# Retimed K and V projection steps in the second layer's attention pipeline

A Trainium2 kernel in raw Bass, reviewed for correctness before it was run.

## The reference

~~~python
import numpy as np
import jax
import jax.numpy as jnp
def _softmax(x, axis=-1):
    return jax.nn.softmax(x, axis=axis)
def _gelu(x):
    return jax.nn.gelu(x, approximate=True)
def _silu(x):
    return jax.nn.silu(x)
def _sigmoid(x):
    return jax.nn.sigmoid(x)
def _layernorm(x, axis=-1, eps=1e-05):
    m = jnp.mean(x, axis=axis, keepdims=True)
    v = jnp.var(x, axis=axis, keepdims=True)
    return (x - m) / jnp.sqrt(v + eps)
def _scatter_add(tgt, idx, src, axis=0):
    return tgt.at[idx].add(src)
def _segment_sum(src, seg, n):
    return jax.ops.segment_sum(src, seg, n)
kernel_name = 'mk_flamingo_gated_d2_seqx_r4_f41447'
def setup_inputs(seed: int=0):
    np.random.seed(seed)
    _w = jnp.asarray
    def _rec_inputs():
        import jax
        import jax.numpy as jnp
        _rk = jax.random.key(seed)
        x = -0.0002928 + 1 * jax.random.normal(jax.random.fold_in(_rk, 1), (32, 128, 256), jnp.float32)
        _lenS = 128 - jax.random.randint(jax.random.fold_in(_rk, 7), (32,), 0, max(1, 128 // 4) + 1, jnp.int32)
        _lenS2 = 128 - jax.random.randint(jax.random.fold_in(_rk, 8), (32,), 0, max(1, 128 // 4) + 1, jnp.int32)
        _ctx_1024P = jax.random.normal(jax.random.fold_in(_rk, 11), (32, 16, 256), jnp.float32)
        _ctx_1024c = jax.random.dirichlet(jax.random.fold_in(_rk, 511), 0.3 * jnp.ones((16,), jnp.float32), (32, 128))
        _ctx_1024t = jnp.einsum('bsk,bkd->bsd', _ctx_1024c, _ctx_1024P)
        _ctx_1024t = _ctx_1024t * jax.lax.rsqrt(jnp.mean(jnp.square(_ctx_1024t)) + 1e-12) * 0.953939
        ctx_1024 = -1.39393e-06 + 0.999914 * (_ctx_1024t + 0.3 * jax.random.normal(jax.random.fold_in(_rk, 611), (32, 128, 256), jnp.float32))
        _validS = jnp.arange(128)[None, :] < _lenS[:, None]
        _validS2 = jnp.arange(128)[None, :] < _lenS2[:, None]
        _causal = jnp.tril(jnp.ones((128, 128), dtype=bool))
        mask_BxS2_ik0 = jnp.where(jnp.broadcast_to(_validS2[:, :], (32, 128)), 0, 1).astype(jnp.int32)
        _g = jax.random.normal(jax.random.fold_in(_rk, 9001), (2, 2), jnp.float32)
        _g = jnp.sign(_g) * jnp.maximum(jnp.abs(_g), 1.0) + (_g == 0) * 1.0
        g_xattn = _g[0]
        g_ffn = _g[1]
        return (x, ctx_1024, mask_BxS2_ik0, g_xattn, g_ffn)
    x, ctx_1024, mask_BxS2_ik0, g_xattn, g_ffn = _rec_inputs()
    def _L0_xattn_setup():
        import jax, jax.numpy as jnp
        import numpy as np
        D_MODEL = 256
        N_HEADS = 16
        D_K = D_MODEL // N_HEADS
        def _mha(Q, K, V, W_Q, b_Q, W_K, b_K, W_V, b_V, W_O, b_O):
            B, S, _ = Q.shape
            def proj(x, W, b):
                y = jnp.einsum('bsd,de->bse', x, W) + b
                return y.reshape(B, S, N_HEADS, D_K).transpose(0, 2, 1, 3)
            q = proj(Q, W_Q, b_Q)
            k = proj(K, W_K, b_K)
            v = proj(V, W_V, b_V)
            scores = jnp.einsum('bhqd,bhkd->bhqk', q, k) / jnp.sqrt(jnp.float32(D_K))
            attn = jax.nn.softmax(scores, axis=-1)
            out = jnp.einsum('bhqk,bhkd->bhqd', attn, v)
            out = out.transpose(0, 2, 1, 3).reshape(B, S, D_MODEL)
            return jnp.einsum('bsd,de->bse', out, W_O) + b_O
        key = jax.random.key(seed)
        ks = jax.random.split(key, 11)
        B, S = (2, 512)
        scale = 1.0 / np.sqrt(D_MODEL)
        inp = {'Q': jax.random.normal(ks[0], (B, S, D_MODEL), jnp.float32), 'K': jax.random.normal(ks[1], (B, S, D_MODEL), jnp.float32), 'V': jax.random.normal(ks[2], (B, S, D_MODEL), jnp.float32), 'W_Q': jax.random.normal(ks[3], (D_MODEL, D_MODEL), jnp.float32) * scale, 'b_Q': jnp.zeros((D_MODEL,), jnp.float32), 'W_K': jax.random.normal(ks[4], (D_MODEL, D_MODEL), jnp.float32) * scale, 'b_K': jnp.zeros((D_MODEL,), jnp.float32), 'W_V': jax.random.normal(ks[5], (D_MODEL, D_MODEL), jnp.float32) * scale, 'b_V': jnp.zeros((D_MODEL,), jnp.float32), 'W_O': jax.random.normal(ks[6], (D_MODEL, D_MODEL), jnp.float32) * scale, 'b_O': jnp.zeros((D_MODEL,), jnp.float32)}
        return inp
    _L0_xattn_all = _L0_xattn_setup()
    _L0_xattn_in = {k: v for k, v in _L0_xattn_all.items() if k in ('W_Q', 'b_Q', 'W_K', 'b_K', 'W_V', 'b_V', 'W_O', 'b_O')}
    del _L0_xattn_all
    def _L0_ffn_setup():
        import jax, jax.numpy as jnp
        import numpy as np
        D_MODEL = 256
        D_FF = 1024
        NUM_EXPERTS = 8
        TOP_K = 2
        BATCH = 4
        SEQ = 512
        key = jax.random.key(seed)
        ks = jax.random.split(key, 8)
        s = 0.02
        x = jax.random.normal(ks[0], (BATCH, SEQ, D_MODEL), dtype=jnp.float32)
        router_w = jax.random.normal(ks[1], (D_MODEL, NUM_EXPERTS), dtype=jnp.float32) * s
        router_b = jnp.zeros((NUM_EXPERTS,), dtype=jnp.float32)
        W1 = jax.random.normal(ks[2], (NUM_EXPERTS, D_MODEL, D_FF), dtype=jnp.float32) * s
        b1 = jnp.zeros((NUM_EXPERTS, D_FF), dtype=jnp.float32)
        W2 = jax.random.normal(ks[3], (NUM_EXPERTS, D_FF, D_MODEL), dtype=jnp.float32) * s
        b2 = jnp.zeros((NUM_EXPERTS, D_MODEL), dtype=jnp.float32)
        return {'x': x, 'router_w': router_w, 'router_b': router_b, 'W1': W1, 'b1': b1, 'W2': W2, 'b2': b2}
    _L0_ffn_all = _L0_ffn_setup()
    _L0_ffn_in = {k: v for k, v in _L0_ffn_all.items() if k in ('router_w', 'router_b', 'W1', 'b1', 'W2', 'b2')}
    del _L0_ffn_all
    def _L1_xattn_setup():
        import jax, jax.numpy as jnp
        import numpy as np
        B, S, LATENT, HEADS = (2, 512, 256, 16)
        DEPTH = LATENT // HEADS
        NEG = 1000000000.0
        key = jax.random.key(seed)
        ks = jax.random.split(key, 7)
        scale = 1.0 / np.sqrt(LATENT)
        return {'q': jax.random.normal(ks[0], (B, S, LATENT), jnp.float32), 'k': jax.random.normal(ks[1], (B, S, LATENT), jnp.float32), 'v': jax.random.normal(ks[2], (B, S, LATENT), jnp.float32), 'v_mask': jax.random.randint(ks[3], (B, S), 0, 2, jnp.int32), 'Wq': jax.random.normal(ks[4], (LATENT, LATENT), jnp.float32) * scale, 'Wk': jax.random.normal(ks[5], (LATENT, LATENT), jnp.float32) * scale, 'Wv': jax.random.normal(ks[6], (LATENT, LATENT), jnp.float32) * scale}
    _L1_xattn_all = _L1_xattn_setup()
    _L1_xattn_in = {k: v for k, v in _L1_xattn_all.items() if k in ('Wq', 'Wk', 'Wv')}
    del _L1_xattn_all
    def _L1_ffn_setup():
        import jax, jax.numpy as jnp
        import numpy as np
        JITTER_EPS = 0.01
        NEG_INF = -jnp.inf
        def sparsemixer_eval(scores, jitter_eps):
            m1 = jnp.max(scores, axis=-1, keepdims=True)
            ind1 = jnp.argmax(scores, axis=-1)
            factor1 = jnp.maximum(jnp.abs(scores), m1)
            mask1 = jax.lax.stop_gradient((m1 - scores) / factor1 > 2.0 * jitter_eps)
            gates1 = jax.nn.softmax(jnp.where(mask1, NEG_INF, scores), axis=-1)
            mult1 = jnp.take_along_axis(gates1, ind1[:, None], axis=-1)[:, 0]
            E = scores.shape[-1]
            onehot1 = ind1[:, None] == jnp.arange(E)[None, :]
            masked_scores = jnp.where(onehot1, NEG_INF, scores)
            m2 = jnp.max(masked_scores, axis=-1, keepdims=True)
            ind2 = jnp.argmax(masked_scores, axis=-1)
            factor2 = jnp.maximum(jnp.abs(scores), m2)
            mask2 = jax.lax.stop_gradient((m2 - scores) / factor2 > 2.0 * jitter_eps)
            gates2 = jax.nn.softmax(jnp.where(mask2, NEG_INF, masked_scores), axis=-1)
            mult2 = jnp.take_along_axis(gates2, ind2[:, None], axis=-1)[:, 0]
            multiplier = jnp.stack([mult1, mult2], axis=-1)
            selected = jnp.stack([ind1, ind2], axis=-1)
            return (multiplier, selected)
        key = jax.random.key(seed)
        k0, k1, k2, k3, k4 = jax.random.split(key, 5)
        B, S, H, F, E = (2, 256, 256, 512, 8)
        scale = 0.02
        return {'hidden_states': jax.random.normal(k0, (B, S, H), dtype=jnp.float32), 'router_w': jax.random.normal(k1, (E, H), dtype=jnp.float32) * scale, 'w_gate': jax.random.normal(k2, (E, F, H), dtype=jnp.float32) * scale, 'w_up': jax.random.normal(k3, (E, F, H), dtype=jnp.float32) * scale, 'w_down': jax.random.normal(k4, (E, H, F), dtype=jnp.float32) * scale}
    _L1_ffn_all = _L1_ffn_setup()
    _L1_ffn_in = {k: v for k, v in _L1_ffn_all.items() if k in ('router_w', 'w_gate', 'w_up', 'w_down')}
    del _L1_ffn_all
    return {'x': x, 'ctx_1024': ctx_1024, 'mask_BxS2_ik0': mask_BxS2_ik0, 'g_xattn': g_xattn, 'g_ffn': g_ffn, 'L0_xattn_W_Q': _L0_xattn_in['W_Q'], 'L0_xattn_b_Q': _L0_xattn_in['b_Q'], 'L0_xattn_W_K': _L0_xattn_in['W_K'], 'L0_xattn_b_K': _L0_xattn_in['b_K'], 'L0_xattn_W_V': _L0_xattn_in['W_V'], 'L0_xattn_b_V': _L0_xattn_in['b_V'], 'L0_xattn_W_O': _L0_xattn_in['W_O'], 'L0_xattn_b_O': _L0_xattn_in['b_O'], 'L0_ffn_router_w': _L0_ffn_in['router_w'], 'L0_ffn_router_b': _L0_ffn_in['router_b'], 'L0_ffn_W1': _L0_ffn_in['W1'], 'L0_ffn_b1': _L0_ffn_in['b1'], 'L0_ffn_W2': _L0_ffn_in['W2'], 'L0_ffn_b2': _L0_ffn_in['b2'], 'L1_xattn_Wq': _L1_xattn_in['Wq'], 'L1_xattn_Wk': _L1_xattn_in['Wk'], 'L1_xattn_Wv': _L1_xattn_in['Wv'], 'L1_ffn_router_w': _L1_ffn_in['router_w'], 'L1_ffn_w_gate': _L1_ffn_in['w_gate'], 'L1_ffn_w_up': _L1_ffn_in['w_up'], 'L1_ffn_w_down': _L1_ffn_in['w_down']}
def reference(x, ctx_1024, mask_BxS2_ik0, g_xattn, g_ffn, L0_xattn_W_Q, L0_xattn_b_Q, L0_xattn_W_K, L0_xattn_b_K, L0_xattn_W_V, L0_xattn_b_V, L0_xattn_W_O, L0_xattn_b_O, L0_ffn_router_w, L0_ffn_router_b, L0_ffn_W1, L0_ffn_b1, L0_ffn_W2, L0_ffn_b2, L1_xattn_Wq, L1_xattn_Wk, L1_xattn_Wv, L1_ffn_router_w, L1_ffn_w_gate, L1_ffn_w_up, L1_ffn_w_down):
    import jax
    import jax.numpy as jnp
    def _L0_xattn_ref(Q, K, V, W_Q, b_Q, W_K, b_K, W_V, b_V, W_O, b_O):
        import jax, jax.numpy as jnp
        import numpy as np
        D_MODEL = 256
        N_HEADS = 16
        D_K = D_MODEL // N_HEADS
        def _mha(Q, K, V, W_Q, b_Q, W_K, b_K, W_V, b_V, W_O, b_O):
            B, S, _ = Q.shape
            def proj(x, W, b):
                y = jnp.einsum('bsd,de->bse', x, W) + b
                return y.reshape(B, S, N_HEADS, D_K).transpose(0, 2, 1, 3)
            q = proj(Q, W_Q, b_Q)
            k = proj(K, W_K, b_K)
            v = proj(V, W_V, b_V)
            scores = jnp.einsum('bhqd,bhkd->bhqk', q, k) / jnp.sqrt(jnp.float32(D_K))
            attn = jax.nn.softmax(scores, axis=-1)
            out = jnp.einsum('bhqk,bhkd->bhqd', attn, v)
            out = out.transpose(0, 2, 1, 3).reshape(B, S, D_MODEL)
            return jnp.einsum('bsd,de->bse', out, W_O) + b_O
        return _mha(Q, K, V, W_Q, b_Q, W_K, b_K, W_V, b_V, W_O, b_O)
    def _L0_ffn_ref(x, router_w, router_b, W1, b1, W2, b2):
        import jax, jax.numpy as jnp
        import numpy as np
        D_MODEL = 256
        D_FF = 1024
        NUM_EXPERTS = 8
        TOP_K = 2
        BATCH = 4
        SEQ = 512
        logits = jnp.einsum('bsd,de->bse', x, router_w) + router_b
        topk_scores, topk_idx = jax.lax.top_k(logits, TOP_K)
        topk_gates = jax.nn.softmax(topk_scores, axis=-1)
        onehot = jax.nn.one_hot(topk_idx, NUM_EXPERTS, dtype=x.dtype)
        combine = jnp.einsum('bsk,bske->bse', topk_gates, onehot)
        combine_e = jnp.moveaxis(combine, -1, 0)
        def expert_step(acc, params):
            w1, bb1, w2, bb2, c = params
            h = jax.nn.relu(jnp.einsum('bsd,df->bsf', x, w1) + bb1)
            y = jnp.einsum('bsf,fd->bsd', h, w2) + bb2
            return (acc + y * c[..., None], None)
        out, _ = jax.lax.scan(expert_step, jnp.zeros_like(x), (W1, b1, W2, b2, combine_e))
        return out
    def _L1_xattn_ref(q, k, v, v_mask, Wq, Wk, Wv):
        import jax, jax.numpy as jnp
        import numpy as np
        B, S, LATENT, HEADS = (2, 512, 256, 16)
        DEPTH = LATENT // HEADS
        NEG = 1000000000.0
        b, sq, _ = q.shape
        sk = k.shape[1]
        wq = (q @ Wq).reshape(b, sq, HEADS, DEPTH).transpose(0, 2, 1, 3)
        wk = (k @ Wk).reshape(b, sk, HEADS, DEPTH).transpose(0, 2, 1, 3)
        wv = (v @ Wv).reshape(b, sk, HEADS, DEPTH).transpose(0, 2, 1, 3)
        scores = jnp.einsum('bhqd,bhkd->bhqk', wq, wk) / jnp.sqrt(jnp.asarray(DEPTH, jnp.float32))
        vm = v_mask.astype(jnp.float32)[:, None, None, :]
        scores = scores - (1.0 - vm) * NEG
        causal = (1.0 - jnp.tril(jnp.ones((sq, sk), jnp.float32))) * NEG
        scores = scores - causal[None, None, :, :]
        probs = jax.nn.softmax(scores, axis=-1)
        out = jnp.einsum('bhqk,bhkd->bhqd', probs, wv)
        return out.transpose(0, 2, 1, 3).reshape(b, sq, LATENT)
    def _L1_ffn_ref(hidden_states, router_w, w_gate, w_up, w_down):
        import jax, jax.numpy as jnp
        import numpy as np
        JITTER_EPS = 0.01
        NEG_INF = -jnp.inf
        def sparsemixer_eval(scores, jitter_eps):
            m1 = jnp.max(scores, axis=-1, keepdims=True)
            ind1 = jnp.argmax(scores, axis=-1)
            factor1 = jnp.maximum(jnp.abs(scores), m1)
            mask1 = jax.lax.stop_gradient((m1 - scores) / factor1 > 2.0 * jitter_eps)
            gates1 = jax.nn.softmax(jnp.where(mask1, NEG_INF, scores), axis=-1)
            mult1 = jnp.take_along_axis(gates1, ind1[:, None], axis=-1)[:, 0]
            E = scores.shape[-1]
            onehot1 = ind1[:, None] == jnp.arange(E)[None, :]
            masked_scores = jnp.where(onehot1, NEG_INF, scores)
            m2 = jnp.max(masked_scores, axis=-1, keepdims=True)
            ind2 = jnp.argmax(masked_scores, axis=-1)
            factor2 = jnp.maximum(jnp.abs(scores), m2)
            mask2 = jax.lax.stop_gradient((m2 - scores) / factor2 > 2.0 * jitter_eps)
            gates2 = jax.nn.softmax(jnp.where(mask2, NEG_INF, masked_scores), axis=-1)
            mult2 = jnp.take_along_axis(gates2, ind2[:, None], axis=-1)[:, 0]
            multiplier = jnp.stack([mult1, mult2], axis=-1)
            selected = jnp.stack([ind1, ind2], axis=-1)
            return (multiplier, selected)
        B, S, H = hidden_states.shape
        E = router_w.shape[0]
        x = hidden_states.reshape(-1, H)
        T = x.shape[0]
        logits = x @ router_w.T
        routing_weights, selected = sparsemixer_eval(logits, JITTER_EPS)
        tok = jnp.arange(T)
        dense_w = jnp.zeros((T, E), dtype=x.dtype)
        dense_w = dense_w.at[tok, selected[:, 0]].add(routing_weights[:, 0])
        dense_w = dense_w.at[tok, selected[:, 1]].add(routing_weights[:, 1])
        out = jnp.zeros_like(x)
        for e in range(E):
            h = jax.nn.silu(x @ w_gate[e].T) * (x @ w_up[e].T)
            out = out + dense_w[:, e:e + 1] * (h @ w_down[e].T)
        return out.reshape(B, S, H)
    x = x + jnp.tanh(g_xattn[0]) * _L0_xattn_ref(_layernorm(x, axis=-1), ctx_1024, ctx_1024, L0_xattn_W_Q, L0_xattn_b_Q, L0_xattn_W_K, L0_xattn_b_K, L0_xattn_W_V, L0_xattn_b_V, L0_xattn_W_O, L0_xattn_b_O)
    x = x + jnp.tanh(g_ffn[0]) * _L0_ffn_ref(_layernorm(x, axis=-1), L0_ffn_router_w, L0_ffn_router_b, L0_ffn_W1, L0_ffn_b1, L0_ffn_W2, L0_ffn_b2)
    x = x + jnp.tanh(g_xattn[1]) * _L1_xattn_ref(_layernorm(x, axis=-1), ctx_1024, ctx_1024, mask_BxS2_ik0, L1_xattn_Wq, L1_xattn_Wk, L1_xattn_Wv)
    x = x + jnp.tanh(g_ffn[1]) * _L1_ffn_ref(_layernorm(x, axis=-1), L1_ffn_router_w, L1_ffn_w_gate, L1_ffn_w_up, L1_ffn_w_down)
    return x
_drawn_inputs = setup_inputs
def setup_inputs(seed=0):
    import zlib
    import numpy as np
    out = dict(_drawn_inputs(seed))
    spreads = {'g_ffn': (-1.0, 0.6),
     'L0_xattn_b_Q': (0.0, 0.453),
     'L0_xattn_b_K': (0.0, 0.8),
     'L0_xattn_b_V': (0.0, 0.1),
     'L0_xattn_b_O': (0.0, 0.1),
     'L0_ffn_router_b': (0.0, 0.1),
     'L0_ffn_b1': (0.0, 0.387),
     'L0_ffn_b2': (0.0, 0.1)}
    factors = {'L1_ffn_router_w': 2.828}
    for name, (base, spread) in spreads.items():
        noise = np.random.default_rng([zlib.crc32(name.encode()), seed]).standard_normal(out[name].shape)
        drawn = base * np.exp(spread * noise) if base else spread * noise
        out[name] = jnp.asarray(drawn.astype(out[name].dtype))
    for name, factor in factors.items():
        out[name] = (out[name] * factor).astype(out[name].dtype)
    return out
~~~

## The kernel before

This version passed the check below.

Parts that the change does not touch are left out, as marked.

~~~python
from contextlib import ExitStack
import numpy as np
import concourse.bass as bass
from concourse import mybir
F32 = mybir.dt.float32
F32R = mybir.dt.float32r
I32 = mybir.dt.int32
U32 = mybir.dt.uint32
ACT = mybir.ActivationFunctionType
ALU = mybir.AluOpType
AX = mybir.AxisListType
B, S, D, NH, DK = 32, 128, 256, 16, 16
T = B * S
E = 8
F0, F1 = 1024, 512
G = 4
NG = B // G
TS = 256
REG = T + TS
NT = (2 * T - E) // TS + E
ROW = D + 2
W0N = 2 * F0 + 8 * D + 8
W1N = 2 * 2 * F1 + 4 * D
EPS = 1e-5
JIT = 0.02
MAGIC = 0x5F3759DF
NEG_L, NEG_R = 320000.0, 3125.0
NPB, NPT = 3, 3
SHIFT = ((0, 0, 0, 0), (0, 0, 0, 0))
C_ID, C_UT, C_ONE, C_CAUS = 0, 128, 256, 384
C_IOTA = 512
C_REG = C_IOTA + 32
C_LT = C_REG + 32
C_TILE = C_LT + 64
C_TOK = C_TILE + NT - E
C_PAD = C_TOK + 2 * B
NC_ = C_PAD + ROW
def constants():
# ... lines 39 to 44 left out
    c[:, C_IOTA:C_IOTA + 32] = np.tile(np.arange(E), G)
    c[:, C_REG:C_REG + 32] = np.tile(np.arange(E) * REG, G)
# ... lines 47 to 111 left out
def program(nc, A):
    ctx = ExitStack()
    with ctx:
        def sb(name, shape, dt=F32):
            return ctx.enter_context(nc.sbuf_tensor(name, shape, dt))
        def sem(name):
            return ctx.enter_context(nc.semaphore(name))
        def done(name):
            return Done(sem(name))
        xs_d = nc.dram_tensor("xs_scr", (E * REG, ROW), F32, kind="Internal").ap()
        ys_d = nc.dram_tensor("ys_scr", (2 * T, D), F32, kind="Internal").ap()
        xs1_d = nc.dram_tensor("xs1_scr", (E * REG, ROW), F32, kind="Internal").ap()
        ys1_d = nc.dram_tensor("ys1_scr", (2 * T, D), F32, kind="Internal").ap()
        cst = sb("cst", [128, NC_])
        X = sb("X", [128, B, D])
        KXR = sb("KXR", [128, 2 * 4096], F32R)
        PTR = sb("PTR", [128, 4096], F32R)
        VA = sb("VA", [128, 3, 2, NH, 17])
        WR = sb("WR", [128, 4, 2, 2, D], F32R)
        QR = sb("QR", [128, 2, 2, 2, 512], F32R)
# ... lines 132 to 134 left out
        XR = sb("XR", [128, 2, G, ROW])
        OT = sb("OT", [128, 2, 2, 2, 128], F32R)
        U4 = sb("U4", [128, 4 * ROW + 4 * D])
        MK = sb("MK", [128, 2, G, 128], F32R)
        IR = sb("IR", [128, 128], F32R)
# ... lines 140 to 153 left out
        LG = sb("LG", [128, G, E])
# ... lines 155 to 157 left out
        MM = sb("MM", [128, 2, G, E])
        SEL = sb("SEL", [128, G, E])
        rt = sb("rt", [128, 8, G, E])
        PX = sb("PX", [128, G, E])
        PM = sb("PM", [128, 2, G, E])
        PF = sb("PF", [128, 2, G])
        PI = sb("PI", [128, 2, 2, G], I32)
        GA = sb("GA", [128, 2, 2, B])
        CR = sb("CR", [128, B + 1, E])
# ... lines 167 to 173 left out
        KX = KXR[:, :].rearrange("p (r z m h k) -> p r z m h k", r=2, z=2, m=2, h=8)
        KXF = KXR[:, :].bitcast(F32).rearrange("p (r n) -> p r n", r=2)
        XS = QR[:, 0, :, 0, :]
        WH = KXR[:, 0:4096]
        WL = KXR[:, 4096:8192]
        HH = PTR[:, 0:2048].rearrange("p (f n) -> p f n", f=8)
        HL = PTR[:, 2048:4096].rearrange("p (f n) -> p f n", f=8)
        XT = PTR[:, 0:2048].rearrange("p (z t n) -> p z t n", z=2, t=2)
        CT = PTR[:, 2048:4096].rearrange("p (z t n) -> p z t n", z=2, t=2)
        b2s = XR[:, :, :, :].rearrange("p k g d -> p (k g d)")[:, 3 * 2 * D:4 * 2 * D].rearrange("p (r d) -> p r d", r=2)
        WS = XR[:, :, :, :].rearrange("p k g d -> p (k g d)")[:, 0:4 * 2 * D].rearrange("p (w t n) -> p w t n", w=4, t=2)
        KT = U1[:, 0:4096].bitcast(F32R).rearrange("p (r b z m k) -> p r b z m k", r=2, b=G, z=2, m=2)
        LT = U2[:, 0:1024].rearrange("p (t n) -> p t n", t=2)
        XN = U2[:, 1024:2048].rearrange("p (g d) -> p g d", g=G)
        XR2 = U2[:, 2040:4104].rearrange("p (k g d) -> p k g d", k=2, g=G)
        CX = U2[:, 2048:4096].rearrange("p (r t n) -> p r t n", r=2, t=2)
        PB = U3[:, 0:NPB * 512].rearrange("p (r h k) -> p r h k", r=NPB, h=4)
        PT = U3[:, NPB * 512:(NPB + NPT) * 512].rearrange("p (r h k) -> p r h k", r=NPT, h=4)
        MI = U3[:, 3072:3584].bitcast(I32).rearrange("p (g k) -> p g k", g=G)
        MF = U3[:, 3584:4096].rearrange("p (g k) -> p g k", g=G)
        HB = U3[:, 0:4096].rearrange("p (r f n) -> p r f n", r=2, f=8)
        YF = [u[:, i * 2048:(i + 1) * 2048].rearrange("p (k g d) -> p k g d", k=2, g=G) for u in (U1, U2, U3) for i in range(2)]
        YL = U4[:, 0:8 * D].rearrange("p (r k d) -> p r k d", r=4, k=2)
        ON = U4[:, 4 * D:6 * D].rearrange("p (r d) -> p r d", r=2)
        xt = U4[:, 0:4 * ROW].rearrange("p (r a d) -> p r a d", r=2, a=2)
        yo = U4[:, 4 * ROW:4 * ROW + 4 * D].rearrange("p (r a d) -> p r a d", r=2, a=2)
        PS = [ctx.enter_context(nc.psum_tensor(f"ps{i}", [128, 512], F32)) for i in range(8)]
# ... lines 201 to 278 left out
        def attention_phase(L, t_ysc, also):
# ... lines 280 to 372 left out
            def proj(dh, dl, w, src, m, t_src, waits_dst, bias, into):
# ... lines 374 to 391 left out
                return tp
            def prep_q(g, m):
                q = [QR[:, g % 2, z, m].rearrange("p (b k) -> p b k", b=G) for z in range(2)]
                tp = proj(*q, 0, XT, m, stage[("xt", g)], fresh(("qt", g % 2)), bqk[:, 0, :], t_q.setdefault(g, []))
                users("xt").append(tp)
            def prep_k(g, m):
                r = g % 2
                tp = proj(KT[:, r, :, 0, m], KT[:, r, :, 1, m], 1, CT, m, stage[("ct", g)], fresh(("kt", r)), bqk[:, 1, :],
                          stage.setdefault(("kt", g), []))
                users("ct").append(tp)
            def spread_k(b):
# ... lines 403 to 412 left out
                t_k[b] = tk
            def prep_v(g, h):
                v = (2 * g + h) % 3
                bank, was, now = misc.take()
# ... lines 417 to 521 left out
                oh, ol = (OT[:, r, z].rearrange("p t n -> p (t n)") for z in range(2))
                ta = act(lambda e: e.activation(oh, bank[:, 0:256], ACT.Copy), tp, fresh(("ot", r)))
                def rest():
                    stage[("ot", b)] = low(oh, ol, bank[:, 0:256], ta)
                    now.append(stage[("ot", b)])
                put_off.append(rest)
            def out_proj(b):
                if L == 1:
                    return
                r = b % 2
                bank, was, now = misc.take()
                for t in range(2):
                    tp = product(bank[:, 0:256], (OT[:, r, 0, t, :], OT[:, r, 1, t, :]), (WR[:, 3, 0, t], WR[:, 3, 1, t]),
                                 t == 0, t == 1, was, stage[("ot", b)], t_ws[3])
                users(("ot", r)).append(tp)
                def rest():
                    t_xup[b] = dve(lambda e: e.scalar_tensor_tensor(X[:, b], bank[:, 0:256], gate_x, X[:, b], ALU.mult, ALU.add), tp, stage[("xb", b)])
                    now.append(t_xup[b])
                put_off.append(rest)
            def stats2(b):
                j = b % G
                t1 = dve(lambda e: e.bn_stats(st6[:, 1, j], X[:, b]), t_xup[b], fresh(("st", 1, j)))
                stage[("st2", b)] = dve(lambda e: e.bn_aggr(mv[:, 1, j], st6[:, 1, j]), t1, fresh(("mv", 1, j)))
            def xr_(g):
                return (XR, "xr") if g < NG - 1 else (XR2, "xr2")
            def of(g, js):
                n = js.stop - js.start
                return slice(g * G + js.start, g * G + js.stop), n, (g, js.start)
            def scale2(g, js):
                bs, n, k = of(g, js)
                stage[("rs2", k)] = rsqrt_start(1, js, [stage[("st2", b)] for b in range(bs.start, bs.stop)])
            def steps2(g, js, n):
                k = of(g, js)[2]
                stage[("rs2", k)] = rsqrt_steps(1, js, stage[("rs2", k)], n, dve if g == NG - 1 else pool)
            def norm2(g, js):
                bs, n, k = of(g, js)
                tl_ = []
                wx = fresh(xr_(g)[1]) if js.start == 0 else []
                for j in range(js.start, js.stop):
                    tl_.append(dve(lambda e, j=j: e.tensor_scalar(
                        xr_(g)[0][:, 0, j, 0:D], X[:, g * G + j], mv[:, 1, j, 0:1], rs[:, 1, 1, j:j + 1], ALU.subtract, ALU.mult),
                        stage[("rs2", k)], wx))
                    users(("mv", 1, j)).append(tl_[-1])
                    users(("rs", 1, js.start)).append(tl_[-1])
                stage[("xr", k)] = tl_
                stage[("wx", k)] = wx
            def copy2(g, js):
                bs, n, k = of(g, js)
                tl_, wx = stage[("xr", k)], stage[("wx", k)]
                more = [act(lambda e: e.activation(xr_(g)[0][:, 1, js, 0:D], xr_(g)[0][:, 0, js, 0:D], ACT.Copy), tl_[-1], wx)]
                for z in range(2):
                    tok = cst[:, C_TOK + z * B + bs.start:C_TOK + z * B + bs.stop]
                    more.append(pool(lambda e, z=z, tok=tok: e.tensor_scalar(xr_(g)[0][:, z, js, D:D + 1].rearrange("p g o -> p (g o)"),
                                                                             tok, 1.0, None, ALU.mult), wx, t_load))
                stage[("xr1", k)] = tl_ + more
            def logits(g, js, t):
                k = of(g, js)[2]
                bank, was, now = misc.take()
                cs = slice(js.start * 128, js.stop * 128)
                for j in range(js.start, js.stop):
                    tp = pe(lambda e, j=j: e.transpose(bank[:, j * 128:(j + 1) * 128], xr_(g)[0][:, 0, j, t * 128:(t + 1) * 128], ident),
                            stage[("xr", k)], was, t_load)
                ta = act(lambda e: e.activation(LT[:, t, cs], bank[:, cs], ACT.Copy), tp, fresh("lt") if js.start == 0 else None)
                now.append(ta)
                users(xr_(g)[1]).append(tp)
                stage.setdefault(("xt2", k), []).append(ta)
            def logits2(g, js):
                bs, n, k = of(g, js)
                bank, was, now = misc.take()
                for j in range(js.start, js.stop):
                    for t in range(2):
                        tp = pe(mm(bank[:, j * E:(j + 1) * E], LT[:, t, j * 128:(j + 1) * 128], rw[:, L, t, :], t == 0, t == 1),
                                was, stage[("xt2", k)], t_load)
                users("lt").append(tp)
                lb = bank[:, js.start * E:js.stop * E].rearrange("p (g e) -> p g e", g=n)
                def rest():
                    w = fresh("lg") if js.start == 0 else None
                    if L == 0:
                        t = dve(lambda e: e.tensor_tensor(LG[:, js], lb, rb[:, None, :].to_broadcast([128, n, E]), ALU.add), tp, w, t_load)
                    else:
                        t = dve(lambda e: e.tensor_copy(LG[:, js], lb), tp, w)
                    now.append(t)
                    stage[("lg", k)] = t
                put_off.append(rest)
            def route(g, js):
                bs, n, k = of(g, js)
                t = stage[("lg", k)]
                first_ = js.start == 0
                tm = [dve(lambda e, j=j: e.max(m8[:, j], LG[:, j]), t) for j in range(js.start, js.stop)]
                ti = [dve(lambda e, j=j: e.max_index(i8[:, j], m8[:, j], LG[:, j]), tm[j - js.start]) for j in range(js.start, js.stop)]
                tf = dve(lambda e: e.tensor_copy(i8f[:, :, js].rearrange("p k g -> p g k"), i8[:, js, 0:2]), ti)
                io = cst[:, C_IOTA:C_IOTA + n * E].rearrange("p (g e) -> p g e", g=n)
                tk = [dve(lambda e, z=z: e.tensor_tensor(MM[:, z, js], io, i8f[:, z, js, None].to_broadcast([128, n, E]), ALU.is_equal),
                          tf, fresh(("mm", z)) if first_ else None) for z in range(2)]
                stage[("sel", k)] = dve(lambda e: e.tensor_tensor(SEL[:, js], MM[:, 0, js], MM[:, 1, js], ALU.add), tk, fresh("sel") if first_ else None)
                stage[("top", k)] = tm, tk
                users("lg").extend(ti)
            def gates(g, js):
                bs, n, key = of(g, js)
                t = stage[("lg", key)]
                tm, tk = stage[("top", key)]
                v1, v2 = m8[:, js, 0], m8[:, js, 1]
                w = fresh("rt") if js.start == 0 else None
                if L == 0:
                    a = rt[:, 0, js, 0]
                    t1 = dve(lambda e: e.tensor_tensor(a, v2, v1, ALU.subtract), tm, w)
                    stage[("gt", key)] = act(lambda e: e.activation(rt[:, 1, js, 0], a, ACT.Exp), t1)
                    return
                tneg = dve(lambda e: e.tensor_scalar(rt[:, 0, js], LG[:, js], -1.0, None, ALU.mult), t, w)
                tabs = dve(lambda e: e.tensor_tensor(rt[:, 0, js], LG[:, js], rt[:, 0, js], ALU.max), tneg)
                te = []
                for k in range(2):
                    vb = m8[:, js, k:k + 1].to_broadcast([128, n, E])
                    a, f, x_ = rt[:, 1 + 3 * k, js], rt[:, 2 + 3 * k, js], rt[:, 3 + 3 * k, js]
                    ta = dve(lambda e, a=a, vb=vb: e.tensor_tensor(a, LG[:, js], vb, ALU.subtract), tm, tabs)
                    tf1 = dve(lambda e, f=f, vb=vb: e.tensor_tensor(f, rt[:, 0, js], vb, ALU.max), tabs, tm)
                    tf2 = dve(lambda e, f=f: e.tensor_scalar(f, f, -JIT, None, ALU.mult), tf1)
                    tf3 = dve(lambda e, f=f, a=a: e.tensor_tensor(f, a, f, ALU.is_ge), tf2, ta)
                    ta2 = dve(lambda e, a=a: e.tensor_scalar(a, a, 0.0, None, ALU.min), tf3)
                    te.append(act(lambda e, a=a, x_=x_: e.activation(x_, a, ACT.Exp), ta2))
                    if k == 1:
                        tq = dve(lambda e, f=f: e.scalar_tensor_tensor(f, MM[:, 0, js], 0.0, f, ALU.is_equal, ALU.mult), tf3, tk)
                    users("lg").append(ta)
                stage[("gt", key)] = te, tq
            def gates2(g, js):
                gs, n, key = of(g, js)
                if L == 0:
                    t3 = dve(lambda e: e.tensor_scalar(rt[:, 2, js, 0], rt[:, 1, js, 0], 1.0, None, ALU.add), stage[("gt", key)])
                    t4 = dve(lambda e: e.reciprocal(GA[:, 0, 0, gs], rt[:, 2, js, 0]), t3)
                    t5 = dve(lambda e: e.tensor_tensor(GA[:, 0, 1, gs], GA[:, 0, 0, gs], rt[:, 1, js, 0], ALU.mult), t4)
                    users("rt").append(t5)
                    stage[("ga", key)] = [t4, t5]
                    return
                te, tq = stage[("gt", key)]
                for k in range(2):
                    f, x_ = rt[:, 2 + 3 * k, js], rt[:, 3 + 3 * k, js]
                    tg_ = dve(lambda e, f=f, x_=x_: e.tensor_tensor(x_, x_, f, ALU.mult), te[k], tq)
                    ts_ = dve(lambda e, x_=x_, k=k: e.tensor_reduce(rt[:, 7, js, k], x_, AX.X, ALU.add), tg_)
                    tr = dve(lambda e, k=k: e.reciprocal(GA[:, 1, k, gs], rt[:, 7, js, k]), ts_)
                    users("rt").append(tr)
                    stage.setdefault(("ga", key), []).append(tr)
            def rows2(g, js):
                gs, n, key = of(g, js)
                for k in range(2):
                    stage[("xr1", key)].append(dve(lambda e, k=k: e.tensor_scalar(
                        xr_(g)[0][:, k, js, D + 1:D + 2].rearrange("p g o -> p (g o)"), GA[:, L, k, gs], th[:, 2 + L:3 + L], None, ALU.mult),
                        stage[("ga", key)], stage[("wx", key)], t_th))
            def rank(g, js):
                bs, n, k = of(g, js)
                bank, was, now = misc.take()
                sv = SEL[:, js].rearrange("p g e -> p (g e)")
                pe(mm(bank[:, 0:n * E], cst[:, C_UT:C_UT + 128], sv, True, True), was, stage[("sel", k)])
                tp = pe(mm(bank[:, 32:32 + n * E], cst[:, C_ONE:C_ONE + 128], sv, True, True))
                users("sel").append(tp)
                stage[("rk", k)] = bank, now, tp
            def rank2(g, js):
                bs, n, k = of(g, js)
                bank, now, tp = stage[("rk", k)]
                tc = t_cr[-1]
                for j in range(n):
                    b = bs.start + j
                    tc = dve(lambda e, b=b, j=j: e.tensor_tensor(CR[:, b + 1], CR[:, b], bank[:, 32 + j * E:32 + (j + 1) * E], ALU.add), tp, tc)
                t_cr.append(tc)
                t1 = dve(lambda e: e.tensor_tensor(PX[:, js], bank[:, 0:n * E].rearrange("p (g e) -> p g e", g=n), CR[:, bs], ALU.add), tc)
                now.append(t1)
                t2 = dve(lambda e: e.tensor_tensor(PX[:, js], PX[:, js], cst[:, C_REG:C_REG + n * E].rearrange("p (g e) -> p g e", g=n), ALU.add), t1)
                t3 = [dve(lambda e, z=z: e.tensor_tensor(PM[:, z, js], MM[:, z, js], PX[:, js], ALU.mult), t2) for z in range(2)]
                users(("mm", 0)).append(t3[0])
                users(("mm", 1)).append(t3[1])
                t4 = dve(lambda e: e.tensor_reduce(PF[:, :, js], PM[:, :, js, :], AX.X, ALU.add), t3)
                r = g % 2
                stage[("pi", k)] = dve(lambda e: e.tensor_copy(PI[:, r, :, js], PF[:, :, js]), t4, fresh(("pi", r)) if js.start == 0 else None)
            def scatter(g, js, z, j):
                r, k = g % 2, of(g, js)[2]
                ts = pool.dma(lambda e: e.indirect_dma_start(
                    xsd, bass.IndirectOffsetOnAxis(ap=PI[:, r, z, j:j + 1], axis=0), xr_(g)[0][:, z, j, :], None),
                    d_sc[r], stage[("pi", k)], stage[("xr1", k)])
                if z == 1 and j == js.stop - 1:
                    users(xr_(g)[1]).append(ts)
                    users(("pi", r)).append(ts)
                    t_scat.append(ts)
            def free_xr2():
                users("xr2").extend(fresh(("cx", 0)) + fresh(("cx", 1)) + fresh("xn"))
            t_cr = [dve(lambda e: e.memset(CR[:, 0], 0.0))]
            NU = 4 * B
            work = {}
            def at(step, fn, *a, early=False):
                work.setdefault((step, early), []).append((fn, a))
            for g in range(NG):
                s0 = 16 * (g - 1)
                at(s0 - 4, load_ctx, g)
                if L == 0 and g:
                    at(s0 - 8, load_x, g)
                at(s0 - 2, prep_ct, g)
                at(s0 + 0, prep_k, g, 0)
                at(s0 + 2, prep_k, g, 1)
                for j in range(G):
                    b = g * G + j
                    at(4 * b - 8, spread_k, b)
                    if L == 1:
                        at(s0 - 5 + j, load_y, b)
                        at(s0 - 3 + j, add_y, b)
                    at(s0 - 2 + j, stats1, b)
                at(s0 + 2, scale1, g)
                at(s0 + 2, steps1, g, (0, 1))
                at(s0 + 3, steps1, g, (2,))
                at(s0 + 5, norm1, g)
                at(s0 + 5, mask, g)
                at(s0 + 6, prep_t, g, 0)
                at(s0 + 6, prep_t, g, 1)
                at(s0 + 8, prep_q, g, 0)
                at(s0 + 10, prep_q, g, 1)
                at(s0 + 12, prep_v, g, 0)
                at(s0 + 14, prep_v, g, 1)
                for j in range(G):
                    b = g * G + j
                    at(4 * b + 6, normal, b, early=True)
                    at(4 * b + 7, turn_o, b)
                    at(4 * b + 9, out_proj, b)
                    at(4 * b + 11, stats2, b)
                parts = [slice(0, G)] if g < NG - 1 else [slice(0, G - 1), slice(G - 1, G)]
                for js in parts:
                    e0 = 16 * g + 4 * js.stop + 8
                    e1, d = (e0 + 8, (2, 4, 5)) if g < NG - 2 else (e0 + 6, (1, 2, 3))
                    at(e0, scale2, g, js)
                    at(e0, steps2, g, js, (0, 1))
                    at(e0 + 1, steps2, g, js, (2,))
                    at(e0 + 3, norm2, g, js)
                    at(e0 + 4, copy2, g, js)
                    at(e0 + 4, logits, g, js, 0)
                    at(e0 + 5, logits, g, js, 1)
                    at(e1, logits2, g, js)
                    at(e1 + d[0], route, g, js)
                    at(e1 + d[0], gates, g, js)
                    at(e1 + d[1], rank, g, js)
                    at(e1 + d[1], gates2, g, js)
                    at(e1 + d[2], rows2, g, js)
                    at(e1 + d[2], rank2, g, js)
                    for n, (z, j) in enumerate([(z, j) for z in range(2) for j in range(js.start, js.stop)]):
                        at(e1 + d[2] + n // 2, scatter, g, js, z, j)
            at(16 * (NG - 1), free_xr2)
            at(1, out_bias)
            for step, fn in also:
                at(step, fn)
            first, end = min(k[0] for k in work), max(k[0] for k in work)
            def on(fn, i):
                if 0 <= i < NU:
                    fn(i)
            for s in range(first, end + 2):
                for fn, a in work.get((s, True), []):
                    fn(*a)
                todo, put_off[:] = put_off[:], []
                for fn in todo:
                    fn()
                on(maxima, s + 3)
                on(shift, s + 2)
                on(probs, s + 2)
                on(turn, s)
                on(turned, s)
                on(scores, s + 4)
                for fn, a in work.get((s, False), []):
                    fn(*a)
                on(weighted, s - 2)
            return t_scat[-2:], t_cr[-1], [t_xup[b] for b in range(B)]
        def pad_rows(L, t_cr):
            xsd = (xs_d, xs1_d)[L]
            t17 = dve(lambda e: e.tensor_tensor(tl[:, 3], CR[:, B], cst[:, C_REG:C_REG + E], ALU.add), t_cr)
            t18 = dve(lambda e: e.tensor_copy(pdi[:, :], tl[:, 3]), t17)
            pad = cst[:, C_PAD:C_PAD + ROW]
            def pads(x, q):
                def put(e):
                    v = e.value_load(pdi[0:1, x:x + 1], min_val=0, max_val=E * REG - TS)
                    return e.dma_start(xsd[bass.ds(v, TS), :].rearrange("(a p) d -> p a d", a=2),
                                       pad[:, None, :].to_broadcast([128, 2, ROW]))
                return q.dma(put, d_pad[x], t18, t_load)
            return pads
        def tile_list(t_cr):
            n = CR[:, B]
            t1 = dve(lambda e: e.tensor_scalar(tli[:, 0], n, float(TS - 1), None, ALU.add), t_cr)
            t2 = dve(lambda e: e.tensor_scalar(tli[:, 1], tli[:, 0], 8, None, ALU.arith_shift_right), t1)
            t3 = dve(lambda e: e.tensor_scalar(tl[:, 0], tli[:, 1], -1.0, 0.0, ALU.add, ALU.max), t2)
            lt = cst[:, C_LT:C_LT + 64].rearrange("p (a b) -> p a b", a=E)
            t4 = dve(lambda e: e.tensor_tensor(tlm[:, :, :], tl[:, 0:1, :].to_broadcast([128, E, E]), lt, ALU.mult), t3)
            t5 = dve(lambda e: e.tensor_reduce(tl[:, 1], tlm[:, :, :], AX.X, ALU.add), t4)
            t6 = dve(lambda e: e.tensor_scalar(tl[:, 2], tl[:, 1], -1.0, None, ALU.add), t5)
            ti = cst[:, C_TILE:C_TILE + NT - E]
            t7 = dve(lambda e: e.tensor_scalar(tv[:, 0], ti, tl[:, 2, E - 1:E], None, ALU.min), t6)
            t8 = dve(lambda e: e.tensor_tensor(tge[:, :, :], tv[:, 0, :, None].to_broadcast([128, NT - E, E]),
                                               tl[:, 1:2, :].to_broadcast([128, NT - E, E]), ALU.is_ge), t7)
            t9 = dve(lambda e: e.tensor_reduce(tv[:, 1], tge[:, :, :], AX.X, ALU.add), t8)
            t10 = dve(lambda e: e.tensor_tensor(tge[:, :, :], tge[:, :, :], tl[:, 0:1, :].to_broadcast([128, NT - E, E]), ALU.mult), t9)
            t11 = dve(lambda e: e.tensor_reduce(tv[:, 2], tge[:, :, :], AX.X, ALU.add), t10)
            t12 = dve(lambda e: e.tensor_tensor(tv[:, 3], tv[:, 0], tv[:, 2], ALU.subtract), t11)
            t13 = dve(lambda e: e.tensor_scalar(tv[:, 2], tv[:, 1], float(REG), float(TS), ALU.mult, ALU.add), t12)
            t14 = dve(lambda e: e.scalar_tensor_tensor(tv[:, 3], tv[:, 3], float(TS), tv[:, 2], ALU.mult, ALU.add), t13)
            t15 = dve(lambda e: e.tensor_copy(tvi[:, 0], tv[:, 1]), t14)
            t16 = dve(lambda e: e.tensor_copy(tvi[:, 1], tv[:, 3]), t15)
            return t16
        def moe_phase(L):
            xsd, ysd = (xs_d, xs1_d)[L], (ys_d, ys1_d)[L]
            WB = [U1, U2]
            WN = (W0N, W1N)[L]
            wsrc = A[("wpack0", "wpack1")[L]]
            NF = (8, 4)[L]
            O2 = (2 * F0, 4 * F1)[L]
            h_ring = Ring([PS[0], PS[1], PS[2], PS[3]])
            x_ring = Ring([PS[6], PS[7]])
            t_wt, t_xl, t_xT, t_b2, t_xi = {}, {}, {}, {}, {}
            t_ys = []
            t_up, t_dn = {}, {}
            up = (0, 1)
            NQ, FW = O2 // (F0, F1)[L], (F0, F1)[L] // 2
            dn = [(x, x + NF * D // 2) for x in (O2, O2 + NF * D // 2)]
            def fetch(i, t_tl, *waits):
                r = i % 2
                def w(e):
                    v = i if i < E else e.value_load(tvi[0:1, 0, i - E:i - E + 1], min_val=0, max_val=E - 1)
                    return e.dma_start(WB[r][:, 0:WN], wsrc[bass.ds(v, 1)].rearrange("e p n -> p (e n)"))
                t_wt[i] = [sp.dma(w, d_fw[r], t_tl if i >= E else None, fresh(("w", r)), *waits)]
            def fetch_x(i, t_tl, *waits):
                r = i % 2
                def xl(e):
                    v = i * REG if i < E else e.value_load(tvi[0:1, 1, i - E:i - E + 1], min_val=0, max_val=E * REG - TS)
                    return e.dma_start(xt[:, r], xsd[bass.ds(v, TS), :].rearrange("(a p) d -> p a d", a=2))
                t_xl[i] = sp.dma(xl, d_fx[r], t_tl if i >= E else None, fresh(("xtile", r)), *waits)
            def fetch_b2(i, t_tl, *waits):
                r = i % 2
                def w2(e):
                    v = i if i < E else e.value_load(tvi[0:1, 0, i - E:i - E + 1], min_val=0, max_val=E - 1)
                    return e.dma_start(b2s[:, r], A["L0_ffn_b2"][bass.ds(v, 1)].rearrange("e n -> (e n)").partition_broadcast(128))
                if L == 0:
                    t_b2[i] = sp.dma(w2, d_b2[r], t_tl if i >= E else None, fresh(("b2", r)), *waits)
            def split(i, part, waits):
                def of(w):
                    if part in up:
                        return w[:, 0:O2].rearrange("p (q f) -> p q f", q=NQ)[:, :, part * FW:(part + 1) * FW]
                    return w[:, part[0]:part[1]]
                src, wh, wl = of(WB[i % 2]), of(WH), of(WL)
                th_ = act(lambda e: e.activation(wh, src, ACT.Copy), t_wt[i], waits)
                q = pool if part in (up[0], dn[1]) else dve
                tl_ = q(lambda e: e.tensor_tensor(wl, src, wh.bitcast(F32), ALU.subtract), th_)
                users(("w", i % 2)).append(tl_)
                return tl_
            def turn_x(i):
                r = i % 2
                bank, was, now = x_ring.take()
                for t in range(2):
                    for a in range(2):
                        tp = pe(lambda e, t=t, a=a: e.transpose(bank[:, t * 256 + a * 128:t * 256 + (a + 1) * 128],
                                                               xt[:, r, a, t * 128:(t + 1) * 128], ident), was, t_xl[i])
                ta = act(lambda e: e.activation(XS[:, 0], bank[:, :], ACT.Copy), tp, fresh("fx"))
                tb = dve(lambda e: e.tensor_tensor(XS[:, 1], bank[:, :], XS[:, 0].bitcast(F32), ALU.subtract), ta)
                now.append(tb)
                t_xT[i] = tb
                ti = dve(lambda e: e.tensor_copy(xi[:, r], xt[:, r, :, D]), t_xl[i], fresh(("xi", r)))
                tg = dve(lambda e: e.tensor_copy(xg[:, r], xt[:, r, :, D + 1]), t_xl[i], fresh(("xg", r)))
                users(("xtile", r)).extend([tp, ti, tg])
                t_xi[i] = [ti, tg]
            def up_parts(i, z, t, f):
                r = i % 2
                c = z * 2 * F1 + t * (F0, F1)[L] + f * 128
                return ((WH[:, c:c + 128], WL[:, c:c + 128]),
                        (XS[:, 0, t * 256:t * 256 + 256], XS[:, 1, t * 256:t * 256 + 256]))
            def hidden(i, half_way):
                r = i % 2
                t_hid[i] = []
                out = []
                wh = fresh(("hb", r))
                if L == 0:
                    b1 = WB[r][:, 2 * F0 + 8 * D:2 * F0 + 8 * D + 8]
                    for f in range(0, NF, 2):
                        bank, was, now = h_ring.take()
                        for ff in (f, f + 1):
                            for t in range(2):
                                tp = product(bank[:, (ff - f) * 256:(ff - f) * 256 + 256], *up_parts(i, 0, t, ff),
                                             t == 0, t == 1, was, t_up[i][ff // (NF // 2)], t_xT[i])
                        for ff in (f, f + 1):
                            ta = act(lambda e, ff=ff, f=f, bank=bank: e.activation(HB[:, r, ff], bank[:, (ff - f) * 256:(ff - f) * 256 + 256],
                                                                                  ACT.Relu, bias=b1[:, ff:ff + 1]), tp, wh, t_wt[i])
                            users(("w", r)).append(ta)
                        now.append(ta)
                        out.append(parts_of_h(r, f, ta))
                        if f % (NF // 2) == NF // 2 - 2:
                            t_hid[i].append(tp)
                            half_way() if f < NF // 2 else None
                else:
                    for f in range(NF):
                        bank, was, now = h_ring.take()
                        for z in range(2):
                            for t in range(2):
                                tp = product(bank[:, z * 256:z * 256 + 256], *up_parts(i, z, t, f), t == 0, t == 1,
                                             was, t_up[i][f // (NF // 2)], t_xT[i])
                        ta = act(lambda e, f=f, bank=bank: e.activation(HB[:, r, f], bank[:, 0:256], ACT.Silu), tp, wh)
                        tb = dve(lambda e, f=f, bank=bank: e.tensor_tensor(HB[:, r, f], HB[:, r, f], bank[:, 256:512], ALU.mult), ta)
                        now.append(tb)
                        if f % 2:
                            out.append(parts_of_h(r, f - 1, tb))
                            t_hid[i].append(tp)
                            half_way() if f < NF // 2 else None
                users("fx").append(tp)
                return out
            t_hid, t_down = {}, {}
            def parts_of_h(r, f, t_h):
                w = t_down.get("last", t_first.get("hh"))
                th_ = dve(lambda e: e.tensor_copy(HH[:, f:f + 2], HB[:, r, f:f + 2]), t_h, w)
                tl_ = dve(lambda e: e.tensor_tensor(HL[:, f:f + 2], HB[:, r, f:f + 2], HH[:, f:f + 2].bitcast(F32), ALU.subtract), th_)
                users(("hb", r)).append(tl_)
                return tl_
            def down(i, t_h):
# ... lines 931 to 1078 left out
def kernel(**inputs):
# ... lines 1080 to 1105 left out
    for n, a in data.items():
        a = _np.ascontiguousarray(a)
        arrays[f"in_{n}"] = a
        aps[n] = nc.dram_tensor(f"in_{n}", a.shape, _mybir.dt.from_np(a.dtype), kind="ExternalInput").ap()
    aps["out"] = nc.dram_tensor("out_0", (B, S, D), _mybir.dt.float32, kind="ExternalOutput").ap()
# ... lines 1111 to 1114 left out
~~~

## The change

In the second layer there is no output projection, so steps that layer 0 spends on it are free on TensorE. The change makes the step offsets of `prep_k` and `prep_v` depend on the layer: for L = 1 the second K half runs one step earlier and both V halves one step later. This spreads the projection matmuls over steps that have slack in that layer, while layer 0 keeps its schedule.

~~~diff
--- before.py
+++ after.py
@@ -713,9 +713,9 @@
                 if L == 0 and g:
                     at(s0 - 8, load_x, g)
                 at(s0 - 2, prep_ct, g)
                 at(s0 + 0, prep_k, g, 0)
-                at(s0 + 2, prep_k, g, 1)
+                at(s0 + (2, 1)[L], prep_k, g, 1)
                 for j in range(G):
                     b = g * G + j
                     at(4 * b - 8, spread_k, b)
                     if L == 1:
@@ -728,12 +728,12 @@
                 at(s0 + 5, norm1, g)
                 at(s0 + 5, mask, g)
                 at(s0 + 6, prep_t, g, 0)
                 at(s0 + 6, prep_t, g, 1)
-                at(s0 + 8, prep_q, g, 0)
-                at(s0 + 10, prep_q, g, 1)
-                at(s0 + 12, prep_v, g, 0)
-                at(s0 + 14, prep_v, g, 1)
+                at(s0 + (8, 8)[L], prep_q, g, 0)
+                at(s0 + (10, 10)[L], prep_q, g, 1)
+                at(s0 + (12, 13)[L], prep_v, g, 0)
+                at(s0 + (14, 15)[L], prep_v, g, 1)
                 for j in range(G):
                     b = g * G + j
                     at(4 * b + 6, normal, b, early=True)
                     at(4 * b + 7, turn_o, b)
~~~

## The check

The check is the build for the chip, then a run in the instruction-level simulator with its race detector on. The run must end, and the outputs must be finite and agree with the reference within bounds. The ways it can end:

A. it passes
B. a data race: two accesses to the same memory (SBUF, PSUM or DRAM) that nothing orders, a PSUM bank conflict among them
C. a semaphore race: a wait that different increments can meet, or an increment or clear that is not ordered with a wait and can change what the wait sees
D. deadlock or hang: instructions wait on each other for ever, whether the build finds the cycle, the simulator stops, or the run times out
E. NaN or inf turns up in an output or on the way
F. wrong values: finite, but they differ from the reference by more than the check allows
G. a read of memory that was never written or still holds another tile's data, or an access out of bounds
H. the build refuses the kernel: no space, an operand or instruction that the hardware rules do not allow, or a check of the builder such as low-precision accumulation
I. the chip stops the program with an error

## The review, before the run

Only emission order changes. This is hand-synchronised code: a consumer waits for the tokens it is given, and `fresh(key)` appears to hand a writer the readers registered so far through `users(key)`. A reader emitted after the next writer is therefore invisible to that writer. Each moved call has to be checked against the next writer of its source and destination.

**K half 1, s0+2 to s0+1 (L = 1).**
- It reads CT, which `prep_ct(g)` wrote at s0-2, and waits `stage[("ct", g)]`. Safe.
- It writes KT slot g%2. The last `spread_k` of group g-2 is at 4(4g-5)-8 = s0-12, before it. The first `spread_k` of group g is at s0+8, after it. Safe.
- The misc bank of `prep_k(g, 0)` is taken at s0. Any part put off runs at the start of s0+1, before this call. Safe.

**V destination VA, slot (2g+h)%3.**
- For h = 1 the previous owner is group g-1, half 0. Its last `weighted` is emitted at step 4(4g-3)+3+2 = 16g-7, and the new write is at 16g-1. Safe.
- For h = 0 the previous owner finished at 16g-15. Safe.
- The first reader of half 0 is `weighted(16g)` at step 16g+2, after the projection at 16g-3. The first reader of half 1 is at 16g+10, after 16g-1. Safe.

**misc banks.** At s0+13 there are two takes: `logits(g-2, t=1)`, then `prep_v(g, 0)`. At s0+15 `out_proj` takes nothing in L = 1. `turn_o` falls on that step, but its opening lines are left out. No sign of a bank reused too early.

**V source CT.** This place deserves the least trust.
- `CT = PTR[:, 2048:4096]` with z=2, t=2 leaves n = 512 = G*128. It holds one group, hi and lo, with no second slot.
- `prep_ct` runs at `at(s0 - 2, prep_ct, g)`. For group g+1 that is step s0+14.
- Before the change, `prep_v(g, 1)` was also at s0+14. `work[(step, early)]` keeps append order and the `for g` loop appends group g first. So `prep_v(g, 1)` was emitted ahead of `prep_ct(g+1)`, and its matmul could be among CT's registered users.
- Now `prep_v(g, 1)` is at s0+15, one step after `prep_ct(g+1)`. That call's `fresh("ct")` can contain both K halves and V half 0, but not V half 1.
- V half 1 waits for `stage[("ct", g)]`, met long ago, and would register its read only for `prep_ct(g+2)`.
- With g = 0, s0 = -16: `prep_ct(1)` is at step -2 and `prep_v(0, 1)` at step -1. The same holds for g = 0..6; only the last group escapes.

The body of `prep_v` is left out. The V projection needs the context in float32r parts, CT is that, and `prep_k` registers as its user in the same way.

**Can another wait order the two by accident?**
- At s0+15 TensorE has passed `turn(s0+15)`, which needs `probs(s0+15)` from step s0+13.
- A misc bank would have been evacuated at s0+13 or at the start of s0+14, ahead of `prep_ct` in that step.
- With three score banks, `scores(s0+19)` waits for `probs(s0+16)`, emitted at s0+14 before the work list.
- None of these covers the CT writes. Two score banks would make it wait for `probs(s0+17)`, emitted after `prep_ct`. That could order the overwrite before the read and turn the race into plainly wrong V for half of each group.

The Trainium skill's architecture overview says engines run in parallel and synchronise only through semaphores. TensorE's read and the elementwise writes of CT are therefore probably unordered, and the race detector should report them. If nothing were reported, batches 4g+2 and 4g+3 could get V from the next group's context.

No wait is added on a later event, so no cycle appears. Shapes, dtypes and space are unchanged.

A 0.07, B 0.80, C 0.01, D 0.02, E 0.01, F 0.07, G 0.01, H 0.01, I 0.00

Forecast: B

## The result

The version failed with a data race.

~~~text
RaceCondition: Single-core race (core 0)
READ(PTR) without proper synchronization with prior op WRITE(PTR) which is Activation instruction #1389, but this READ is only synchronized with Activation instructions through #1388.
Prior Instruction I-8113 : ACT Activation wait:S[d_ctx1]>=80 out=[dt.float32r@PTR_set+2048:[[4096, 128], [1, 1024]]] in=[dt.float32@U2_set+3072:[[4104, 128], [1, 1024]], 0, 1, 0] func=ActivationFunctionType.Copy  update:S[s_act]++1
Current Instruction I-22914 :  PE Matmult out=[dt.float32@ps6_set:[[512, 128], [1, 256]]] in=[dt.float32r@WR_set+2048:[[4096, 128], [1, 256]], dt.float32r@PTR_set+2304:[[4096, 128], [1, 128]]] start_tensor_calc=True stop_tensor_calc=False tile_size=(128, 128) tile_position=(0, 0) 
~~~

## The repair

A later version passed the same check. Against the failing version:

~~~diff
--- before.py
+++ after.py
@@ -726,19 +726,19 @@
                 at(s0 + 2, steps1, g, (0, 1))
                 at(s0 + 3, steps1, g, (2,))
                 at(s0 + 5, norm1, g)
                 at(s0 + 5, mask, g)
                 at(s0 + 6, prep_t, g, 0)
                 at(s0 + 6, prep_t, g, 1)
                 at(s0 + (8, 8)[L], prep_q, g, 0)
                 at(s0 + (10, 10)[L], prep_q, g, 1)
                 at(s0 + (12, 13)[L], prep_v, g, 0)
-                at(s0 + (14, 15)[L], prep_v, g, 1)
+                at(s0 + (14, 14)[L], prep_v, g, 1)
                 for j in range(G):
                     b = g * G + j
                     at(4 * b + 6, normal, b, early=True)
                     at(4 * b + 7, turn_o, b)
                     at(4 * b + 9, out_proj, b)
                     at(4 * b + 11, stats2, b)
                 parts = [slice(0, G)] if g < NG - 1 else [slice(0, G - 1), slice(G - 1, G)]
                 for js in parts:
                     e0 = 16 * g + 4 * js.stop + 8
~~~

## Why

Both instructions in the message can be decoded from the declared layouts, and they are the pair that the change reordered.

**The writer.** It is an ACT `Copy` into `PTR+2048`, 1024 elements, from `U2+3072`.
- `CT = PTR[:, 2048:4096]` is viewed as z, t, n with z=2 and t=2. So n is 512, and the write covers z=0, the high half of CT, for a whole group.
- `CX = U2[:, 2048:4096]` with r=2 puts `U2+3072` at slot r=1.
- The instruction waits `S[d_ctx1]>=80`. If each load adds 16 and slot 1 serves groups 1, 3, 5 and 7, layer 0 brings the count to 64. The fifth load is then group 1 of layer 1. The loading code is left out, so this count is an inference, though it agrees with the number exactly.

**The reader.** It is a PE matmul that reads `WR+2048` and `PTR+2304`.
- Each of the four matrices in `WR` takes 2·2·256 = 1024 elements, so offset 2048 is matrix 2. `proj` is called with 0 for Q and 1 for K, and `out_proj` uses 3, so matrix 2 is V.
- `PTR+2304` is 256 elements into CT: z=0, t=0, n=256. With 128 columns per batch, that is the third batch of the group, the start of V half 1. `start_tensor_calc=True` fits the first matmul of that product.

**The order.** CT holds one group and has no second slot. `at(s0 - 2, prep_ct, g)` puts `prep_ct(g+1)` at step 16g-2.
- Before the change, `prep_v(g, 1)` at s0+14 was also at 16g-2. The `for g` loop had appended it first, so it was emitted first.
- The line `at(s0 + (14, 15)[L], prep_v, g, 1)` moved it to 16g-1 in layer 1, after the overwrite. With g=0 these are steps -2 and -1.

A `prep_ct(g+1)` emitted first has no token for a matmul that does not exist yet. The later matmul has no token for the new write either. The tool says that PE is synchronised with ACT through #1388, while the write is #1389. PE's knowledge of ACT ends one instruction short of the overwrite.

Waiting for #1389 would not help. It would order the read after the overwrite, and V would be built from the next group's context. The read has to come first.

**The repair.** The only changed line is `at(s0 + (14, 14)[L], prep_v, g, 1)`. It puts the call back in the same step, ahead of `prep_ct(g+1)` in append order, so its reads can again be among the readers that CT's next writer awaits. This cures the order rather than hiding the report: the group's last CT read is again emitted ahead of the write that replaces the data.

The other retimings, `prep_k(g, 1)` at s0+1 and `prep_v(g, 0)` at s0+13, stay in the version that passed. Both are still emitted before s0+14 and have nothing to do with the fault. The `(8, 8)` and `(10, 10)` edits change nothing.

**Not settled.** The bodies of `prep_v` and `prep_ct` are left out, so the exact token lists are inferred. What brought PE to #1388 is not shown, nor are any output values from the failing version.

## On a chip

Yes, it would very probably do harm: ACT could replace CT with the next group's context before or while PE reads it, giving finite but wrong V for two batches of a group in layer 1. This rests on the code, where CT has one slot, and on the Trainium skill's architecture overview, which says engines run in parallel and synchronise only through semaphores; no run on a chip is shown.

## The review in hindsight

The review was right in letter, buffer and trips. The deciding step was to compare the moved call with the next writer of its source: "`prep_ct` runs at `at(s0 - 2, prep_ct, g)`. For group g+1 that is step s0+14", set against the new s0+15 and the append order within one step. Working out that n = 512 leaves CT no second slot closed the other way out.

It also asked whether some other wait might order the pair by accident and found none that reached the CT write. The message bears that out, with PE synchronised through #1388 and the write at #1389. The predicted batches, the third and fourth of a group, agree with the printed offset `PTR+2304`. Its example pair, `prep_ct(1)` at step -2 and `prep_v(0, 1)` at step -1, agrees with the count of 80 on `d_ctx1`, given one load of 16 per group.

There is one slip, without effect: `out_proj`, at 4b+9, falls on s0+13 and not on s0+15, and in layer 1 it takes no bank on either. Its search for accidental ordering depended on the number of score banks, which it could not see, and it said so by treating three banks and two in turn.

## What to carry to other kernels

When a call moves to another step of a hand-synchronised software pipeline, find the next writer of every buffer it reads and compare the two steps for consecutive trips, including the order inside one step. Where a writer is handed just the readers registered so far, as `fresh` appears to do here, all reads of a single-slot buffer's old data must be emitted before the code that refills it. A wait for the refill, added on the reader's side, is no cure when the refill comes first, since it makes the reader use the next trip's data.
